# Order of the Pool engine's row scatter and second-norm statistics at the start of the attention drain

A Trainium2 kernel in raw Bass, reviewed for correctness before it was run.

## The reference

~~~python
import numpy as np
import jax
import jax.numpy as jnp
def _softmax(x, axis=-1):
    return jax.nn.softmax(x, axis=axis)
def _gelu(x):
    return jax.nn.gelu(x, approximate=True)
def _silu(x):
    return jax.nn.silu(x)
def _sigmoid(x):
    return jax.nn.sigmoid(x)
def _layernorm(x, axis=-1, eps=1e-05):
    m = jnp.mean(x, axis=axis, keepdims=True)
    v = jnp.var(x, axis=axis, keepdims=True)
    return (x - m) / jnp.sqrt(v + eps)
def _scatter_add(tgt, idx, src, axis=0):
    return tgt.at[idx].add(src)
def _segment_sum(src, seg, n):
    return jax.ops.segment_sum(src, seg, n)
kernel_name = 'mk_early_fusion_d1_tok_img1024_r4_94a5b7'
def setup_inputs(seed: int=0):
    np.random.seed(seed)
    _w = jnp.asarray
    def _rec_inputs():
        import jax
        import jax.numpy as jnp
        _rk = jax.random.key(seed)
        x = -0.00016672 + 0.999947 * jax.random.normal(jax.random.fold_in(_rk, 1), (64, 3, 96, 96), jnp.float32)
        txt = 0.00180885 + 1.15405 * jax.random.normal(jax.random.fold_in(_rk, 2), (64, 77, 256), jnp.float32)
        return (x, txt)
    x, txt = _rec_inputs()
    def _L0_tok_setup():
        import jax, jax.numpy as jnp
        import numpy as np
        PATCH = 16
        def _patchify(x, p):
            B, C, H, W = x.shape
            nh, nw = (H // p, W // p)
            x = x.reshape(B, C, nh, p, nw, p)
            x = x.transpose(0, 2, 4, 1, 3, 5)
            return x.reshape(B, nh * nw, C * p * p)
        key = jax.random.key(seed)
        k1, k2, k3, k4, k5 = jax.random.split(key, 5)
        B, C, H = (64, 3, 96)
        d_model = 256
        p = PATCH
        num_patches = (H // p) ** 2
        in_dim = p * p * C
        x = jax.random.normal(k1, (B, C, H, H), dtype=jnp.float32)
        bound = 1.0 / np.sqrt(in_dim)
        W = jax.random.uniform(k2, (d_model, in_dim), dtype=jnp.float32, minval=-bound, maxval=bound)
        b = jax.random.uniform(k3, (d_model,), dtype=jnp.float32, minval=-bound, maxval=bound)
        cls_token = jax.random.normal(k4, (1, 1, d_model), dtype=jnp.float32)
        pos_enc = jax.random.normal(k5, (1, num_patches + 1, d_model), dtype=jnp.float32)
        return {'x': x, 'W': W, 'b': b, 'cls_token': cls_token, 'pos_enc': pos_enc}
    _L0_tok_all = _L0_tok_setup()
    _L0_tok_in = {k: v for k, v in _L0_tok_all.items() if k in ('W', 'b', 'cls_token', 'pos_enc')}
    del _L0_tok_all
    def _L0_attn_setup():
        import jax, jax.numpy as jnp
        import numpy as np
        B, S, E, H = (4, 1024, 256, 16)
        D = E // H
        def _xavier(key, out_f, in_f):
            lim = float(np.sqrt(6.0 / (in_f + out_f)))
            return jax.random.uniform(key, (out_f, in_f), jnp.float32, -lim, lim)
        def _feature_map(t):
            return jax.nn.elu(t) + 1.0
        key = jax.random.key(seed)
        ks = jax.random.split(key, 9)
        x = jax.random.normal(ks[0], (B, S, E), jnp.float32)
        Wq = _xavier(ks[1], E, E)
        Wk = _xavier(ks[2], E, E)
        Wv = _xavier(ks[3], E, E)
        Wo = _xavier(ks[4], E, E)
        bq = jnp.zeros((E,), jnp.float32)
        bk = jnp.zeros((E,), jnp.float32)
        bv = jnp.zeros((E,), jnp.float32)
        bo = jnp.zeros((E,), jnp.float32)
        return {'x': x, 'Wq': Wq, 'bq': bq, 'Wk': Wk, 'bk': bk, 'Wv': Wv, 'bv': bv, 'Wo': Wo, 'bo': bo}
    _L0_attn_all = _L0_attn_setup()
    _L0_attn_in = {k: v for k, v in _L0_attn_all.items() if k in ('Wq', 'bq', 'Wk', 'bk', 'Wv', 'bv', 'Wo', 'bo')}
    del _L0_attn_all
    def _L0_ffn_setup():
        import jax, jax.numpy as jnp
        import numpy as np
        B, S, H, I, E = (2, 1024, 256, 128, 8)
        key = jax.random.key(seed)
        ks = jax.random.split(key, 5)
        scale_h = 1.0 / np.sqrt(H)
        scale_i = 1.0 / np.sqrt(I)
        return {'hidden_states': jax.random.normal(ks[0], (B, S, H), dtype=jnp.float32), 'gate_w': jax.random.normal(ks[1], (E, H), dtype=jnp.float32) * scale_h, 'w_gate': jax.random.normal(ks[2], (E, I, H), dtype=jnp.float32) * scale_h, 'w_up': jax.random.normal(ks[3], (E, I, H), dtype=jnp.float32) * scale_h, 'w_down': jax.random.normal(ks[4], (E, H, I), dtype=jnp.float32) * scale_i}
    _L0_ffn_all = _L0_ffn_setup()
    _L0_ffn_in = {k: v for k, v in _L0_ffn_all.items() if k in ('gate_w', 'w_gate', 'w_up', 'w_down')}
    del _L0_ffn_all
    return {'x': x, 'txt': txt, 'L0_tok_W': _L0_tok_in['W'], 'L0_tok_b': _L0_tok_in['b'], 'L0_tok_cls_token': _L0_tok_in['cls_token'], 'L0_tok_pos_enc': _L0_tok_in['pos_enc'], 'L0_attn_Wq': _L0_attn_in['Wq'], 'L0_attn_bq': _L0_attn_in['bq'], 'L0_attn_Wk': _L0_attn_in['Wk'], 'L0_attn_bk': _L0_attn_in['bk'], 'L0_attn_Wv': _L0_attn_in['Wv'], 'L0_attn_bv': _L0_attn_in['bv'], 'L0_attn_Wo': _L0_attn_in['Wo'], 'L0_attn_bo': _L0_attn_in['bo'], 'L0_ffn_gate_w': _L0_ffn_in['gate_w'], 'L0_ffn_w_gate': _L0_ffn_in['w_gate'], 'L0_ffn_w_up': _L0_ffn_in['w_up'], 'L0_ffn_w_down': _L0_ffn_in['w_down']}
def reference(x, txt, L0_tok_W, L0_tok_b, L0_tok_cls_token, L0_tok_pos_enc, L0_attn_Wq, L0_attn_bq, L0_attn_Wk, L0_attn_bk, L0_attn_Wv, L0_attn_bv, L0_attn_Wo, L0_attn_bo, L0_ffn_gate_w, L0_ffn_w_gate, L0_ffn_w_up, L0_ffn_w_down):
    import jax
    import jax.numpy as jnp
    def _L0_tok_ref(x, W, b, cls_token, pos_enc):
        import jax, jax.numpy as jnp
        import numpy as np
        PATCH = 16
        def _patchify(x, p):
            B, C, H, W = x.shape
            nh, nw = (H // p, W // p)
            x = x.reshape(B, C, nh, p, nw, p)
            x = x.transpose(0, 2, 4, 1, 3, 5)
            return x.reshape(B, nh * nw, C * p * p)
        B = x.shape[0]
        patches = _patchify(x, PATCH)
        proj = jnp.einsum('bnf,df->bnd', patches, W) + b
        cls = jnp.broadcast_to(cls_token, (B, 1, cls_token.shape[-1]))
        out = jnp.concatenate([cls, proj], axis=1) + pos_enc
        return out
    def _L0_attn_ref(x, Wq, bq, Wk, bk, Wv, bv, Wo, bo):
        import jax, jax.numpy as jnp
        import numpy as np
        B, S, E, H = (4, 1024, 256, 16)
        D = E // H
        def _xavier(key, out_f, in_f):
            lim = float(np.sqrt(6.0 / (in_f + out_f)))
            return jax.random.uniform(key, (out_f, in_f), jnp.float32, -lim, lim)
        def _feature_map(t):
            return jax.nn.elu(t) + 1.0
        b, s, _ = x.shape
        Q = (x @ Wq.T + bq).reshape(b, s, H, D)
        K = (x @ Wk.T + bk).reshape(b, s, H, D)
        V = (x @ Wv.T + bv).reshape(b, s, H, D)
        Q = _feature_map(Q)
        K = _feature_map(K)
        KV = jnp.einsum('bshd,bshe->bhde', K, V)
        K_sum = K.sum(axis=1)
        Z = 1.0 / (jnp.einsum('bshd,bhd->bsh', Q, K_sum) + 1e-06)
        out = jnp.einsum('bshd,bhde,bsh->bshe', Q, KV, Z)
        out = out.reshape(b, s, E)
        out = out @ Wo.T + bo
        return out
    def _L0_ffn_ref(hidden_states, gate_w, w_gate, w_up, w_down):
        import jax, jax.numpy as jnp
        import numpy as np
        B, S, H, I, E = (2, 1024, 256, 128, 8)
        b, s, h = hidden_states.shape
        x = hidden_states.reshape(-1, h)
        logits = x @ gate_w.T
        top_v = jnp.max(logits, axis=-1)
        sel = jnp.argmax(logits, axis=-1)
        rw = jax.nn.sigmoid(top_v)
        out = jnp.zeros_like(x)
        n_exp = gate_w.shape[0]
        for e in range(n_exp):
            mask = (sel == e).astype(x.dtype)
            xs = x * (rw * mask)[:, None]
            g = xs @ w_gate[e].T
            u = xs @ w_up[e].T
            out = out + u * jax.nn.silu(g) @ w_down[e].T
        return out.reshape(b, s, h)
    h = _L0_tok_ref(x, L0_tok_W, L0_tok_b, L0_tok_cls_token, L0_tok_pos_enc)
    h = jnp.concatenate([h, txt], axis=1)
    h = h + _L0_attn_ref(_layernorm(h, axis=-1), L0_attn_Wq, L0_attn_bq, L0_attn_Wk, L0_attn_bk, L0_attn_Wv, L0_attn_bv, L0_attn_Wo, L0_attn_bo)
    h = h + _L0_ffn_ref(_layernorm(h, axis=-1), L0_ffn_gate_w, L0_ffn_w_gate, L0_ffn_w_up, L0_ffn_w_down)
    return h
_drawn_inputs = setup_inputs
def setup_inputs(seed=0):
    import zlib
    import numpy as np
    out = dict(_drawn_inputs(seed))
    spreads = {'L0_attn_bq': (0.0, 2.0),
     'L0_attn_bk': (0.0, 2.0),
     'L0_attn_bv': (0.0, 0.1),
     'L0_attn_bo': (0.0, 0.1)}
    factors = {}
    for name, (base, spread) in spreads.items():
        noise = np.random.default_rng([zlib.crc32(name.encode()), seed]).standard_normal(out[name].shape)
        drawn = base * np.exp(spread * noise) if base else spread * noise
        out[name] = jnp.asarray(drawn.astype(out[name].dtype))
    for name, factor in factors.items():
        out[name] = (out[name] * factor).astype(out[name].dtype)
    return out
~~~

## The kernel before

This version passed the check below.

Parts that the change does not touch are left out, as marked.

~~~python
from contextlib import ExitStack
import numpy as np
import concourse.bass as bass
from concourse import mybir
F32 = mybir.dt.float32
F32R = mybir.dt.float32r
BF16 = mybir.dt.bfloat16
I32 = mybir.dt.int32
U32 = mybir.dt.uint32
ALU = mybir.AluOpType
ACT = mybir.ActivationFunctionType
AX_X = mybir.AxisListType.X
P = 128
IMAGES = 64
PAIRS = IMAGES // 2
PATCHES = 36
CLS_AT = PATCHES
TXT = 77
TOK = PATCHES + 1 + TXT
TOKENS = IMAGES * TOK
D = 256
KC = D // P
FEAT = 768
FC = FEAT // P
HEADS = 16
DH = D // HEADS
HPC = P // DH
KVW = P + HPC
EXPERTS = 8
INNER = 128
REGION = TOKENS + P
ROW = D + 4
SHIFT, GAIN, ID = D, D + 1, D + 2
OCT = 8
QW = 256
TILES = (TOKENS + EXPERTS * (P - 1)) // P
NO_TOKEN = 1 << 20
LN_EPS = 1e-5
Z_EPS = 1e-6
CONSTS = {
# ... lines 41 to 44 left out
class Turn:
    def __init__(self, m, c, unroll=4):
        self.m, self.c, self.unroll, self.fixed = m, c, unroll, isinstance(m, int)
        self.n = unroll * m + c
    def __add__(self, k):
# ... lines 50 to 52 left out
    def had(self, back):
        return not self.fixed or self.n - back >= 0
    def within(self, count):
        return not self.fixed or 0 <= self.n < count
    def upto(self, back=0, per=1):
        return per * (self.n - back + 1)
# ... lines 59 to 62 left out
def build(nc, x, txt, w_tok, pos, tok_b, cls, wq, bq, wkv, bkv, wo, bo, gate, wgu, wdown, ids, consts, out):
    scratch = nc.dram_tensor("sorted_rows", (EXPERTS * REGION + P, ROW), F32, kind="Internal").ap()
    with ExitStack() as ctx:
        def sb(name, shape, dt=F32, at=ctx):
            return at.enter_context(nc.sbuf_tensor(name, shape, dt))
        def parts(name, shape, at=ctx):
            return sb(name + "_hi", shape, F32R, at), sb(name + "_lo", shape, F32R, at)
        def ps(name, shape):
            return ctx.enter_context(nc.psum_tensor(name, shape, F32))
        def sem(name):
            return ctx.enter_context(nc.semaphore(name))
# ... lines 74 to 169 left out
        X_UNIT = (FC // 2) * OCT * PATCHES
# ... lines 171 to 174 left out
        GU, DOWN = KC * 2 * INNER, D
        expert_raw = rows_all[:, 0:TILES // 2, :].rearrange("p t w -> p (t w)")[:, 0:EXPERTS * (GU + DOWN)]
        RAW_PAIRS = -(-EXPERTS * (GU + DOWN) // (2 * ROW))
# ... lines 178 to 185 left out
        def is_last(p):
            return p.fixed and p.n == PAIRS - 1
        def attention_bank(p):
            return b_kvp[:, 1, :] if is_last(p) else b_gate[:, :]
# ... lines 190 to 257 left out
        chosen_ready = sem("chosen_ready")
        so_far_ready = sem("so_far_ready")
        tanh_ready = sem("tanh_ready")
        rank_done = sem("rank_done")
        place_ready = sem("place_ready")
        field_step = sem("field_step")
        scattered = [sem(f"scattered{k}") for k in range(4)]
        down_hi_ready = sem("down_hi_ready")
        down_lo_ready = sem("down_lo_ready")
        table_pe = sem("table_pe")
        table_step = sem("table_step")
        table_ready = sem("table_ready")
        tail_zeroed = sem("tail_zeroed")
        row_loaded = [sem(f"row_loaded{k}") for k in range(4)]
        xs_ready = sem("xs_ready")
        turn_x_done = sem("turn_x_done")
        xsT_hi_ready = sem("xsT_hi_ready")
        xsT_lo_ready = sem("xsT_lo_ready")
        gu_done = sem("gu_done")
        silu_ready = sem("silu_ready")
        act_ready = sem("act_ready")
        turn_a_done = sem("turn_a_done")
        actT_hi_ready = sem("actT_hi_ready")
        actT_lo_ready = sem("actT_lo_ready")
        down_done = sem("down_done")
        result_ready = sem("result_ready")
        id_copied = sem("id_copied")
        stored = [sem(f"stored{k}") for k in range(4)]
        SMALL_DMAS, WEIGHT_DMAS = 5, 5
        CONST_DMAS = len(CONSTS) + 1
        UNITS = 2 * IMAGES // OCT
        STEADY_A, STEADY_B, UNROLL_B = (2, 6), (1, 7), 8
        BEFORE_A, AFTER_A = range(0, 4 * STEADY_A[0]), range(4 * STEADY_A[1], PAIRS + 5)
        BEFORE_B, AFTER_B = range(-5, UNROLL_B * STEADY_B[0]), range(UNROLL_B * STEADY_B[1], TILES + 3)
        GU_STEP, DOWN_STEP = PAIRS - EXPERTS, PAIRS - EXPERTS // 2
        def ahead(eng, value):
            return value if isinstance(value, int) else eng.to_reg(value)
        def walk(eng, before, steady, after, step, unroll=4):
            for i in before:
                step(Turn(0, i, unroll))
            with eng.Fori(steady[0], steady[1]) as m:
                for c in range(unroll):
                    step(Turn(m, c, unroll))
            for i in after:
                step(Turn(0, i, unroll))
        def units(eng, unit, order):
            for what in order:
                if what == "steady":
                    with eng.Fori(1, UNITS // 4 - 1) as m:
                        for c in range(4):
                            unit(Turn(m, c))
                elif isinstance(what, int):
                    unit(Turn(0, what))
                else:
                    what()
        block = ctx.enter_context(nc.Block())
        @block.sync
        def _(sp):
            def load_unit(u):
                k = u.slot(4)
                if u.had(4):
                    sp.wait_ge(x_lo_ready, u.upto(4))
                sp.dma_start(x_in[:, k * X_UNIT:(k + 1) * X_UNIT], x[bass.ds(u.n, 1)]).then_inc(x_loaded[k], 16)
            def load_text(p):
                if p.had(2):
                    sp.wait_ge(mv1_ready, p.upto(2))
                sp.dma_start(rows_all[CLS_AT + 1:TOK, bass.ds(2 * p.n, 2), 0:D],
                             txt[:, bass.ds(2 * p.n, 2)]).then_inc(s_in[p.slot(2)], 16)
            W_HALF = FC // 2 * D
            sp.dma_start(w_tok_raw[:, 0:W_HALF], w_tok[:, 0:W_HALF]).then_inc(s_tokw, 16)
            load_unit(Turn(0, 0))
            sp.dma_start(w_tok_raw[:, W_HALF:], w_tok[:, W_HALF:]).then_inc(s_tokw2, 16)
            load_unit(Turn(0, 1))
            for to, what in ((pos_s, pos), (tokb_s, tok_b), (cls_s, cls), (bq_s, bq), (gate_s, gate)):
                sp.dma_start(to[:], what).then_inc(s_small, 16)
            for n in (2, 3):
                load_unit(Turn(0, n))
            for k, c in con.items():
                sp.dma_start(c[:], consts[k]).then_inc(s_const, 16)
            sp.dma_start(ids_s[:], ids).then_inc(s_const, 16)
            load_unit(Turn(0, 4))
            sp.dma_start(wkv_raw, wkv).then_inc(s_weights, 16)
            load_unit(Turn(0, 5))
            sp.dma_start(wq_raw, wq).then_inc(s_weights, 16)
            sp.dma_start(wo_raw, wo).then_inc(s_weights, 16)
            sp.dma_start(bkv_s[:], bkv.to_broadcast([TOK, 2 * D])).then_inc(s_weights, 16)
            sp.dma_start(bias_row[:], bo).then_inc(s_weights, 16)
            load_unit(Turn(0, 6))
            for n in (0, 1):
                load_text(Turn(0, n))
            load_unit(Turn(0, 7))
            with sp.Fori(2, UNITS // 4) as m:
                for c in range(4):
                    load_unit(Turn(m, c))
            for n in (2, 3):
                load_text(Turn(0, n))
            BEFORE_EXPERTS = GU_STEP // 4 - 1
            with sp.Fori(1, BEFORE_EXPERTS) as m:
                for c in range(4):
                    load_text(Turn(m, c))
            sp.wait_ge(h2_ready, RAW_PAIRS)
            for e in range(EXPERTS):
                at = e * (GU + DOWN)
                sp.dma_start(expert_raw[:, at:at + GU], wgu[:, e * GU:(e + 1) * GU]).then_inc(s_expert_w, 16)
                sp.dma_start(expert_raw[:, at + GU:at + GU + DOWN], wdown[:, e * DOWN:(e + 1) * DOWN]).then_inc(s_expert_w, 16)
            with sp.Fori(BEFORE_EXPERTS, PAIRS // 4) as m:
                for c in range(4):
                    load_text(Turn(m, c))
            sp.wait_ge(s_prep, 1)
            sp.dma_start(scratch[EXPERTS * REGION:EXPERTS * REGION + P, :], tail_rows[:]).then_inc(tail_zeroed, 16)
            sp.wait_ge(table_ready, 1)
            tail = [sp.alloc_register(f"tail{e}") for e in range(EXPERTS)]
            sp.reg_load(tail, tail_at[0:1, :])
            for e in range(EXPERTS):
                at = sp.snap(tail[e], min_val=0, max_val=EXPERTS * REGION - P)
                sp.dma_start(scratch[bass.ds(at, P), :], tail_rows[:]).then_inc(tail_zeroed, 16)
            sp.wait_ge(table_ready, 2)
            start = [sp.alloc_register(f"start{k}") for k in range(4)]
            sp.reg_load(start, slot_row[0:1, 0:4])
            sp.wait_ge(tail_zeroed, 16 * (EXPERTS + 1))
            for k in range(4):
                sp.wait_ge(scattered[k], 2 * 16 * PAIRS // 4)
            sp.wait_ge(h2_ready, PAIRS)
            sp.wait_ge(gu_lo_ready, EXPERTS)
            sp.wait_ge(down_lo_ready, EXPERTS)
            def load_tile(t, again):
                k = t.slot(4)
                if again:
                    sp.wait_ge(row_loaded[k], 16 * t.rounds(4, 4))
                at = sp.snap(start[k], min_val=0, max_val=EXPERTS * REGION)
                sp.dma_start(rows_all[:, bass.ds(t.n, 1), :], scratch[bass.ds(at, P), :]).then_inc(row_loaded[k], 16)
            for n in range(4):
                load_tile(Turn(0, n), False)
            with sp.Fori(1, TILES // 4) as m:
                sp.reg_load(start, slot_row[0:1, bass.ds(4 * m, 4)])
                for c in range(4):
                    load_tile(Turn(m, c), True)
            for k in range(4):
                sp.wait_ge(stored[k], 16 * TILES // 4)
        @block.gpsimd
        def _(pool):
            G = nc.gpsimd
            def rstd(mv, ve, to, shift, ready, chain, p, ring):
                k = p.slot(ring)
                until = ahead(pool, p.upto())
                pool.wait_ge(s_prep, 1)
                pool.wait_ge(ready, until)
                G.tensor_scalar(ve[:, 0, :], mv[:, k, :, 1], LN_EPS, None, ALU.add).then_inc(chain, 1)
                G.tensor_scalar(ve[:, 1, :], mv[:, k, :, 0], -1.0, None, ALU.mult).then_inc(chain, 1)
                pool.wait_ge(chain, p.upto(1, 4) + 2)
                G.tensor_tensor(to[:, k, :], ve[:, 0, :], half_neg[0:TOK, :], ALU.pow).then_inc(chain, 1)
                pool.wait_ge(chain, p.upto(1, 4) + 3)
                G.tensor_tensor(shift[:, k, :], ve[:, 1, :], to[:, k, :], ALU.mult).then_inc(chain, 1)
            def scatter(p):
                k = p.slot(4)
                until = ahead(pool, p.upto())
                pool.wait_ge(s_prep, 1)
                pool.wait_ge(tanh_ready, until)
                G.tensor_scalar(route_w[:], tanh_top[:, p.slot(2), :], 1.0, 0.5, ALU.add, ALU.mult).then_inc(field_step, 1)
                G.tensor_copy(rows[:, k, :, ID].bitcast(I32), ids_s[:, bass.ds(2 * p.n, 2)]).then_inc(field_step, 1)
                pool.wait_ge(field_step, p.upto(1, 5) + 1)
                G.tensor_tensor(rows[:, k, :, GAIN], route_w[:], rstd2[:, k, :], ALU.mult).then_inc(field_step, 1)
                G.tensor_tensor(rows[:, k, :, SHIFT], route_w[:], shift2[:, k, :], ALU.mult).then_inc(field_step, 1)
                until = ahead(pool, p.upto())
                pool.wait_ge(s_prep, 1)
                pool.wait_ge(place_ready, until)
                G.tensor_copy(place[:, k, :], place_f[:, k, :]).then_inc(field_step, 1)
                until = ahead(pool, p.upto(0, 5))
                pool.wait_ge(s_prep, 1)
                pool.wait_ge(field_step, until)
                for b in range(2):
                    G.indirect_dma_start(
                        out=scratch[0:EXPERTS * REGION, :],
                        out_offset=bass.IndirectOffsetOnAxis(ap=place[:, k, b:b + 1], axis=0),
                        in_=rows[:, k, b, :], in_offset=None).then_inc(scattered[k], 16)
            def step(i):
                if (i - 4).within(PAIRS):
                    p = i - 4
                    pool.wait_ge(chosen_ready, p.upto())
                    if p.had(1):
                        pool.wait_ge(rank_done, p.upto(1))
                    G.tensor_tensor(so_far[0:TOK, (p + 1).slot(2)], so_far[0:TOK, p.slot(2)], chosen[:, p.slot(2)],
                                    ALU.add).then_inc(so_far_ready, 1)
                if (i + 3).within(PAIRS):
                    p = i + 3
                    until = ahead(pool, p.upto(1))
                    pool.wait_ge(s_prep, 1)
                    if p.had(1):
                        pool.wait_ge(back_done, until)
                    G.tensor_copy(tokT[:, :, :, 0:PATCHES], tokT_all[:, :, bass.ds(2 * p.n, 2), :]).then_inc(tokT_ready, 1)
                if (i + 2).within(PAIRS):
                    rstd(mv1, ve1, rstd1, shift1, mv1_ready, rstd1_step, i + 2, 2)
                if i.within(PAIRS):
                    p = i
                    until, until2 = ahead(pool, p.upto()), ahead(pool, p.upto(1))
                    pool.wait_ge(s_prep, 1)
                    pool.wait_ge(kv_parts, until)
                    if p.had(1):
                        pool.wait_ge(kvm_done, until2)
                    G.tensor_tensor(k_sb[:], k_exp[:], k_relu[:], ALU.add).then_inc(k_ready, 1)
                if (i - 2).within(PAIRS):
                    rstd(mv2, ve2, rstd2, shift2, mv2_ready, rstd2_step, i - 2, 4)
                if (i - 4).within(PAIRS):
                    scatter(i - 4)
                if i.fixed and GU_STEP <= i.n < PAIRS:
                    e = i.n - GU_STEP
                    at = e * (GU + DOWN)
                    pool.wait_ge(gu_hi_ready, e + 1)
                    G.tensor_tensor(wgu_lo[:, e].rearrange("p k d -> p (k d)"), expert_raw[:, at:at + GU],
                                    wgu_hi[:, e].rearrange("p k d -> p (k d)").bitcast(F32), ALU.subtract).then_inc(gu_lo_ready, 1)
            pool.wait_ge(s_prep, 1)
            pool.wait_ge(patches_ready, 1)
            step(Turn(0, -3))
            pool.wait_ge(s_weights, 16 * WEIGHT_DMAS)
            left = bias_row
            for r in range(3):
                G.tensor_copy(bias_part[:, r, :], left[:]).then_inc(s_bias_chain, 1)
                if r < 2:
                    pool.wait_ge(s_bias_chain, 2 * r + 1)
                    G.tensor_tensor(bias_left[:], left[:], bias_part[:, r, :], ALU.subtract).then_inc(s_bias_chain, 1)
                    pool.wait_ge(s_bias_chain, 2 * r + 2)
                left = bias_left
            step(Turn(0, -2))
            for n, (lo, raw, hi) in enumerate(((wq_lo, wq_raw, wq_hi), (wo_lo, wo_raw, wo_hi))):
                pool.wait_ge(w_hi, 4 + n)
                G.tensor_tensor(lo[:].rearrange("p k d -> p (k d)"), raw, hi[:].rearrange("p k d -> p (k d)").bitcast(F32),
                                ALU.subtract).then_inc(w_lo2, 1)
            step(Turn(0, -1))
            pool.wait_ge(s_const, 16 * CONST_DMAS)
            pool.wait_ge(s_posb, 2)
            pool.wait_ge(patches_ready, IMAGES // OCT)
            walk(pool, BEFORE_A, STEADY_A, AFTER_A, step)
            def tile_step(j):
                if (j - 1).within(TILES):
                    t = j - 1
                    until, until2 = ahead(pool, 16 * t.rounds(4)), ahead(pool, 16 * t.rounds(4, 4))
                    pool.wait_ge(s_prep, 1)
                    pool.wait_ge(row_loaded[t.slot(4)], until)
                    if t.had(4):
                        pool.wait_ge(stored[t.slot(4)], until2)
                    G.tensor_copy(result_id[:, t.slot(4):t.slot(4) + 1],
                                  rows_all[:, bass.ds(t.n, 1), ID].bitcast(I32)).then_inc(id_copied, 1)
                if (j - 2).within(TILES):
                    t = j - 2
                    k = t.slot(4)
                    until = ahead(pool, t.upto())
                    pool.wait_ge(s_prep, 1)
                    pool.wait_ge(id_copied, until)
                    pool.wait_ge(result_ready, until)
                    G.indirect_dma_start(
                        out=out, out_offset=bass.IndirectOffsetOnAxis(ap=result_id[:, k:k + 1], axis=0),
                        in_=result[:, k, :], in_offset=None,
                        bounds_check=TOKENS - 1, oob_is_err=False).then_inc(stored[k], 16)
            walk(pool, BEFORE_B, STEADY_B, AFTER_B, tile_step, UNROLL_B)
        @block.scalar
        def _(act):
            S = nc.scalar
            def unit(u):
                k = u.slot(4)
                act.wait_ge(x_loaded[k], 16 * u.rounds(4))
                if u.had(2):
                    act.wait_ge(unit_done, u.upto(2))
                S.copy(xp_hi[:, u.slot(2)].rearrange("p f n -> p (f n)"), x_in[:, k * X_UNIT:(k + 1) * X_UNIT]).then_inc(x_hi_ready, 1)
            def turned(bank):
                return bank[:, 0:4 * TOK].rearrange("p (k t) -> p k t", k=KC)
            def down_high(n):
                act.wait_ge(back_done, PAIRS)
                for e in (2 * n - 2, 2 * n - 1):
                    at = e * (GU + DOWN) + GU
                    last = S.copy(wdown_hi[:, e], expert_raw[:, at:at + DOWN])
                last.then_inc(down_hi_ready, 2)
            def attention_high(p):
                act.wait_ge(turn_attn_done, p.upto())
                if p.had(1):
                    act.wait_ge(wo_done, p.upto(1))
                S.copy(attnT_hi[:], turned(attention_bank(p))).then_inc(attnT_hi_ready, 1)
            def step(i):
                if (i - 4).within(PAIRS):
                    p = i - 4
                    act.wait_ge(top_ready, p.upto())
                    if p.had(2):
                        act.wait_ge(field_step, p.upto(2, 5))
                    S.activation(tanh_top[:, p.slot(2), :], top[:, p.slot(2), :], ACT.Tanh, scale=0.5).then_inc(tanh_ready, 1)
                if (i + 1).within(PAIRS):
                    p = i + 1
                    act.wait_ge(turn_done, p.upto())
                    if p.had(2):
                        act.wait_ge(q_done, p.upto(2))
                    S.copy(xnT_hi[:, p.slot(2), :, 0:2 * TOK], turned(b_turn)).then_inc(xnT_hi_ready, 1)
                if (i - 2).within(PAIRS) and not (i.fixed and i.n == PAIRS + 1):
                    attention_high(i - 2)
                if (i - 3).within(PAIRS):
                    p = i - 3
                    k = p.slot(4)
                    act.wait_ge(rstd2_step, p.upto(0, 4))
                    if p.had(1):
                        act.wait_ge(turn2_done, p.upto(1))
                    for b in range(2):
                        last = S.activation(xn2[:, b, :], rows[:, k, b, 0:D], ACT.Identity,
                                            bias=shift2[:, k, b:b + 1], scale=rstd2[:, k, b:b + 1])
                    last.then_inc(xn2_ready, 1)
                if i.fixed and GU_STEP <= i.n < PAIRS:
                    e = i.n - GU_STEP
                    act.wait_ge(s_expert_w, 32 * EXPERTS)
                    at = e * (GU + DOWN)
                    S.copy(wgu_hi[:, e].rearrange("p k d -> p (k d)"), expert_raw[:, at:at + GU]).then_inc(gu_hi_ready, 1)
                if i.fixed and DOWN_STEP < i.n < PAIRS:
                    down_high(i.n - DOWN_STEP)
                if i.fixed and i.n == PAIRS:
                    attention_high(i - 1)
                if i.within(PAIRS):
                    p = i
                    act.wait_ge(k_in_ready, p.upto())
                    if p.had(1):
                        act.wait_ge(k_ready, p.upto(1))
                    S.activation(k_neg[:], k_in[:], ACT.Relu, scale=-1.0).then_inc(k_neg_ready, 1)
                    S.activation(k_relu[:], k_in[:], ACT.Relu).then_inc(k_in_used, 1)
                    act.wait_ge(k_neg_ready, p.upto())
                    S.activation(k_exp[:], k_neg[:], ACT.Exp, scale=-1.0).then_inc(kv_parts, 1)
                if (i + 2).within(PAIRS):
                    p = i + 2
                    until, until2 = ahead(act, p.upto(0, 4)), ahead(act, p.upto(1))
                    act.wait_ge(s_small, 16)
                    act.wait_ge(rstd1_step, until)
                    if p.had(1):
                        act.wait_ge(turn_done, until2)
                    for b in range(2):
                        last = S.activation(xn[:, b, :], rows_all[0:TOK, bass.ds(2 * p.n + b, 1), 0:D], ACT.Identity,
                                            bias=shift1[:, p.slot(2), b:b + 1], scale=rstd1[:, p.slot(2), b:b + 1])
                    last.then_inc(xn_ready, 1)
                if (i - 3).within(PAIRS):
                    p = i - 3
                    act.wait_ge(turn2_done, p.upto())
                    if p.had(1):
                        act.wait_ge(gate_done, p.upto(1))
                    S.copy(xn2T[:], turned(b_turn)).then_inc(xn2T_ready, 1)
                if i.fixed and i.n == PAIRS:
                    down_high(i.n - DOWN_STEP)
                if i.within(PAIRS):
                    p = i
                    act.wait_ge(q_done, p.upto())
                    if p.had(1):
                        act.wait_ge(q_ready, p.upto(1))
                    for c in range(KC):
                        at = b_qo[:, c * QW:c * QW + 2 * TOK]
                        S.activation(q_exp[:, c, :], at, ACT.Exp, bias=bq_s[:, c:c + 1])
                        last = S.activation(q_relu[:, c, :], at, ACT.Relu, bias=bq_s[:, c:c + 1])
                    last.then_inc(q_parts, 1)
                if (i + 3).within(PAIRS):
                    p = i + 3
                    until = ahead(act, p.upto())
                    act.wait_ge(s_small, 16)
                    act.wait_ge(back_done, until)
                    S.activation(rows_all[0:PATCHES + 1, bass.ds(2 * p.n, 2), 0:D],
                                 b_tok[0:PATCHES + 1, :].rearrange("p (b d) -> p b d", b=2), ACT.Copy).then_inc(h_ready, 1)
            def w_tok_part(h, arrived):
                half, at = slice(h * FC // 2, (h + 1) * FC // 2), slice(h * FC // 2 * D, (h + 1) * FC // 2 * D)
                act.wait_ge(arrived, 16)
                S.copy(w_tok_hi[:, half].rearrange("p f d -> p (f d)"), w_tok_raw[:, at]).then_inc(w_hi, 1)
            def weights(hi, raw, wait=False):
                if wait:
                    act.wait_ge(s_weights, 16 * WEIGHT_DMAS)
                S.copy(hi[:].rearrange("p k d -> p (k d)"), raw).then_inc(w_hi, 1)
            def bias_rows():
                act.wait_ge(s_bias_chain, 5)
                for r in range(3):
                    act.dma_start(bias3[r:r + 1, :], bias_part[:, r, :]).then_inc(s_bias_dma, 16)
                act.wait_ge(s_small, 16 * SMALL_DMAS)
            units(act, unit, [
                lambda: w_tok_part(0, s_tokw), 0, lambda: w_tok_part(1, s_tokw2), 1,
                2, 3, lambda: weights(wkv_hi, wkv_raw, True), "steady", lambda: step(Turn(0, -3)),
                12, lambda: weights(wq_hi, wq_raw), bias_rows, 13, lambda: weights(wo_hi, wo_raw),
                14, lambda: step(Turn(0, -2)), 15, lambda: step(Turn(0, -1))])
            walk(act, BEFORE_A, STEADY_A, AFTER_A, step)
            S.activation(silu_ahead[:], bq_s[:, 0:1], ACT.Silu)
            def tile_step(j):
                if j.within(TILES):
                    t = j
                    act.wait_ge(gu_done, t.upto())
                    S.activation(silu_g[:, t.slot(2)], b_tile(b_gu, t, INNER), ACT.Silu).then_inc(silu_ready, 1)
                if (j + 2).within(TILES):
                    t = j + 2
                    act.wait_ge(turn_x_done, t.upto())
                    S.copy(xsT_hi[:, t.slot(4)], b_tile(b_x, t, KC * P).rearrange("p (k t) -> p k t", k=KC)).then_inc(xsT_hi_ready, 1)
                if (j - 1).within(TILES):
                    t = j - 1
                    act.wait_ge(turn_a_done, t.upto())
                    if t.had(2):
                        act.wait_ge(down_done, t.upto(2))
                    S.copy(actT_hi[:, t.slot(2)], b_tile(b_a, t, P)).then_inc(actT_hi_ready, 1)
                if (j + 4).within(TILES):
                    t = j + 4
                    until = ahead(act, t.upto())
                    act.wait_ge(s_small, 16)
                    act.wait_ge(affine_ready, until)
                    S.activation(xs[:, t.slot(4)], rows_all[:, bass.ds(t.n, 1), 0:D], ACT.Identity,
                                 bias=affine[:, t.slot(4), 0:1], scale=affine[:, t.slot(4), 1:2]).then_inc(xs_ready, 1)
            walk(act, BEFORE_B, STEADY_B, AFTER_B, tile_step, UNROLL_B)
        @block.vector
        def _(dve):
            V = nc.vector
            def low(to, whole, high):
                return V.tensor_tensor(to, whole, high.bitcast(F32), ALU.subtract)
# ... lines 661 to 695 left out
            def unit(u):
                k = u.slot(4)
                dve.wait_ge(x_hi_ready, u.upto())
                low(xp_lo[:, u.slot(2)].rearrange("p f n -> p (f n)"), x_in[:, k * X_UNIT:(k + 1) * X_UNIT],
                    xp_hi[:, u.slot(2)].rearrange("p f n -> p (f n)")).then_inc(x_lo_ready, 1)
                if u.c % 2 == 0 and u.had(2):
                    patches_out(2 * u.m + u.c // 2 - 1, (u.c // 2 - 1) % 2)
            def wkv_part():
# ... lines 704 to 769 left out
            def step(i):
                starting = i.fixed and i.n < 0
                if (i - 4).within(PAIRS):
                    p = i - 4
# ... lines 774 to 783 left out
                if (i - 1).within(PAIRS):
# ... lines 785 to 790 left out
                    V.tensor_tensor(kv_sb[:].rearrange("p b k w -> p (b k) w"),
                                    b_att[:, :, 0:KC * KVW].rearrange("p b (k w) -> p b k w", k=KC),
                                    mask[:].rearrange("p (a w) -> p a w", a=1).to_broadcast([P, 2 * KC, KVW]),
                                    ALU.mult).then_inc(kv_ready, 1)
                if (i + 1).within(PAIRS) and not starting:
                    tokens_low(i + 1)
                if (i - 2).within(PAIRS) and not (i.fixed and i.n == PAIRS + 1):
                    attention_low(i - 2)
                if (i - 4).within(PAIRS):
# ... lines 800 to 809 left out
                if (i + 2).within(PAIRS):
                    stats_1(i + 2)
                if (i + 1).within(PAIRS) and starting:
                    tokens_low(i + 1)
                if i.within(PAIRS):
# ... lines 815 to 827 left out
                    last.then_inc(v_ready, 1)
                draining = i.fixed and i.n >= PAIRS
                if draining and (i - 1).within(PAIRS):
                    attention(i - 1)
                if draining and (i - 4).within(PAIRS):
                    places(i - 4)
                if (i - 2).within(PAIRS):
                    residual(i - 2)
                    if i.fixed and i.n == PAIRS:
                        attention_low(i - 1)
                    stats_2(i - 2)
                if not draining and (i - 4).within(PAIRS):
                    places(i - 4)
                if not draining and (i - 1).within(PAIRS):
                    attention(i - 1)
                if i.fixed and DOWN_STEP < i.n <= PAIRS:
                    down_parts(i.n - DOWN_STEP)
            def down_parts(n):
# ... lines 846 to 913 left out
        def _(pe):
            T = nc.tensor
# ... lines 916 to 920 left out
            def unit(u):
                if u.fixed and u.n < 2:
                    pe.wait_ge(w_lo, u.n + 1)
                pe.wait_ge(x_lo_ready, u.upto())
                if u.c % 2 == 0 and u.had(4):
                    pe.wait_ge(patches_ready, 2 * u.m + u.c // 2 - 1)
                for c, bank in enumerate((b_kvp, b_att)):
# ... lines 928 to 933 left out
            def turn_attention(p):
                pe.wait_ge(attn_ready, p.upto())
                if not is_last(p):
                    if p.had(2):
                        pe.wait_ge(ranked_ready, p.upto(2))
# ... lines 939 to 956 left out
            def step(i):
                if (i - 1).within(PAIRS):
                    p = i - 1
                    pe.wait_ge(k_ready, p.upto())
                    pe.wait_ge(v_ready, p.upto())
                    if not p.had(1):
                        pe.wait_ge(room_ready, 1)
                    if p.had(1):
# ... lines 965 to 970 left out
                if (i + 1).within(PAIRS):
# ... lines 972 to 981 left out
                    last.then_inc(turn_done, 1)
                if (i - 2).within(PAIRS) and not (i.fixed and i.n == PAIRS + 1):
                    turn_attention(i - 2)
                draining = i.fixed and i.n >= PAIRS
                if draining and (i - 1).within(PAIRS):
                    apply(i - 1)
                if i.within(PAIRS):
# ... lines 989 to 998 left out
                if (i - 2).within(PAIRS):
# ... lines 1000 to 1012 left out
                    last.then_inc(wo_done, 1)
                if i.fixed and i.n == PAIRS:
                    turn_attention(i - 1)
                if not draining and (i - 1).within(PAIRS):
                    apply(i - 1)
                if (i - 4).within(PAIRS):
# ... lines 1019 to 1071 left out
                if (i - 3).within(PAIRS):
                    p = i - 3
                    pe.wait_ge(xn2T_ready, p.upto())
                    if (p + 1).within(PAIRS) and not is_last(p + 1):
                        pe.wait_ge(attnT_lo_ready, p.upto(-1))
                    else:
# ... lines 1078 to 1112 left out
            def tile_step(j):
                if j.slot(UNROLL_B) == 0 and j.had(0):
                    if j.had(UNROLL_B):
                        for k in (UNROLL_B - 2, UNROLL_B - 1):
# ... lines 1117 to 1146 left out
def constants():
# ... lines 1148 to 1154 left out
    return {
# ... lines 1156 to 1158 left out
        "c_weight8": np.tile((EXPERTS - e).astype(f), (TOK, 1)),
# ... lines 1160 to 1168 left out
def kernel(**inputs):
# ... lines 1170 to 1201 left out
    for name, a in layout.items():
        a = _np.ascontiguousarray(a)
        arrays[f"in_{name}"] = a
        args[name] = nc.dram_tensor(f"in_{name}", a.shape, _mybir.dt.from_np(a.dtype), kind="ExternalInput").ap()
    out = nc.dram_tensor("out_0", (TOKENS, D), _mybir.dt.float32, kind="ExternalOutput").ap()
# ... lines 1207 to 1211 left out
~~~

## The change

When the attention pipeline starts to drain, at step `PAIRS`, the vector engine already produces the places of pair `i - 4` before the second-norm statistics of pair `i - 2`. The Pool engine is given the same order for that one step: it writes the routing fields and issues the two indirect DMAs of pair 28 first, and only then computes the reciprocal deviation of pair 30. The scatter can then leave while the residual and statistics of pair 30 are still being computed. All other steps keep their order.

~~~diff
--- before.py
+++ after.py
@@ -454,11 +454,14 @@
                     pool.wait_ge(kv_parts, until)
                     if p.had(1):
                         pool.wait_ge(kvm_done, until2)
                     G.tensor_tensor(k_sb[:], k_exp[:], k_relu[:], ALU.add).then_inc(k_ready, 1)
+                first_scatter = i.fixed and i.n == PAIRS
+                if first_scatter:
+                    scatter(i - 4)
                 if (i - 2).within(PAIRS):
                     rstd(mv2, ve2, rstd2, shift2, mv2_ready, rstd2_step, i - 2, 4)
-                if (i - 4).within(PAIRS):
+                if (i - 4).within(PAIRS) and not first_scatter:
                     scatter(i - 4)
                 if i.fixed and GU_STEP <= i.n < PAIRS:
                     e = i.n - GU_STEP
                     at = e * (GU + DOWN)
~~~

## The check

The check is the build for the chip, then a run in the instruction-level simulator with its race detector on. The run must end, and the outputs must be finite and agree with the reference within bounds. The ways it can end:

A. it passes
B. a data race: two accesses to the same memory (SBUF, PSUM or DRAM) that nothing orders, a PSUM bank conflict among them
C. a semaphore race: a wait that different increments can meet, or an increment or clear that is not ordered with a wait and can change what the wait sees
D. deadlock or hang: instructions wait on each other for ever, whether the build finds the cycle, the simulator stops, or the run times out
E. NaN or inf turns up in an output or on the way
F. wrong values: finite, but they differ from the reference by more than the check allows
G. a read of memory that was never written or still holds another tile's data, or an access out of bounds
H. the build refuses the kernel: no space, an operand or instruction that the hardware rules do not allow, or a check of the builder such as low-precision accumulation
I. the chip stops the program with an error

## The review, before the run

**Which trip changes.** `PAIRS` is 32 and `AFTER_A` is `range(24, 37)`, so step 32 is unrolled with a fixed `Turn`. `first_scatter = i.fixed and i.n == PAIRS` is false in the `Fori` body and in every other fixed step. The new order at step 32 is `so_far` add(28), scatter(28), rstd(30). Step 33 stays add(29), rstd(31), scatter(29). The second condition has `not first_scatter`, so each pair is scattered exactly once. `field_step` still ends at 5 × 32, and each `scattered[k]` still receives 16 increments of 16.

**Deadlock.** scatter(28) waits for `tanh_ready` ≥ 29, `place_ready` ≥ 29 and its own `field_step` counts.
- On the vector engine, `if draining and (i - 4).within(PAIRS): places(i - 4)` stands before `residual(i - 2)` and `stats_2(i - 2)`. places(28) therefore precedes the `mv2_ready` increment that rstd(30) waits for.
- The old order already blocked Pool on that later event. Nothing before stats_2(30) can need a Pool instruction after add(28).
- On ACT, tanh(28) opens step 32. It needs `field_step` ≥ 135, which scatter(26) supplied. xn2(29), later in that step, needs `rstd2_step` ≥ 120, which Pool step 31 supplied. xn2(30), the consumer of rstd(30), is in ACT step 33. There is no cycle.

**Semaphore counts.** `rstd2_step` is incremented only by the rstd2 calls and `field_step` only by scatters. The order within each is unchanged, so `p.upto(1, 4) + 2` (122 for pair 30) and `p.upto(1, 5) + 1` (141 for pair 28) still name the same instructions.

**Ring slots.** scatter(28) uses slot 0 of `rows`, `rstd2`, `shift2` and `place`. rstd(30) writes slot 2 of `rstd2` and `shift2`. They do not overlap. rstd(28), which filled slot 0, ran at step 30, and later own-engine waits separate it from scatter(28). scatter(30) reads slot 2 at step 34, after scatter(29) has waited for its own later increments. `tanh_top` slot 0 and `route_w` are used as before. The fields at columns D to D+2 do not touch the `0:D` that ACT reads.

**`so_far`.** add(28), scatter(28), rstd(30), add(29) still leaves Pool waits between successive adds, so the read of the previous sum stays ordered.

**Least trusted place: `ve2`.** It has no ring. The last instruction of rstd(30) reads `ve[:, 1, :]`, and rstd waits only for the first three increments of its chain. The second `tensor_scalar` of rstd(31) overwrites `ve[:, 1, :]`. Formerly scatter(28) and its wait for `field_step` ≥ 145 lay between them. Now only add(29) does, with waits on `chosen_ready` ≥ 30 and `rank_done` ≥ 29, followed by `mv2_ready` ≥ 32. In the code shown, none of these clearly depends on `rstd2_step` reaching 124: ACT consumes that in step 33 for xn2(30), and its use by turn2(30) in PE lies in omitted lines.

What remains is a write after a read on one in-order engine, over the same partitions. The Trainium skill's "GPSIMD Engine Reference" says each Q7 core works on its own 16 partitions and starts the next instruction after finishing its share of the last; the danger it names is reading partitions another core wrote. Here each core finishes its read before its own overwrite, so the values are safe. A race detector that demands a completed wait even for same-engine write-after-read would object. The explicit same-engine waits visible here all guard reads of fresh writes, so they do not settle that rule. The overwrite of `ve[:, 0, :]` is closed by the wait for increment 3.

**Numerics, shapes, build.** No operand, shape or dtype changes. The same instructions run on the same data, and no new allocation or uninitialised read appears.

Chances: A 0.70, B 0.20, C 0.02, D 0.04, E 0.005, F 0.015, G 0.01, H 0.005, I 0.005.

Forecast: A

## The result

The version failed with a data race.

~~~text
RaceCondition: Single-core race (core 0)
WRITE(ve2) without proper synchronization with prior op READ(ve2) which is Pool instruction #568, but this WRITE is only synchronized with Pool instructions through #567.
Prior Instruction I-1489 :  PL TensorTensor wait:S[rstd2_step]>=123 out=[dt.float32@shift2_set+4:[[8, 114], [1, 2]]] in=[dt.float32@ve2_set+2:[[4, 114], [1, 2]], dt.float32@rstd2_set+4:[[8, 114], [1, 2]]] op=AluOpType.mult  update:S[rstd2_step]++1
Current Instruction I-1496 :  PL TensorScalarPtr out=[dt.float32@ve2_set+2:[[4, 114], [1, 2]]] in=[dt.float32@mv2_set+12:[[16, 114], [2, 2]], -1] op0=AluOpType.mult reverse0=False op1=AluOpType.bypass reverse1=False apply_transpose=False is_tensor_scalar_addr=False is_scalar_tensor_tensor=False is_tensor_tensor_scan=False negate_second_output=False  update:S[rstd2_step]++1
~~~

## The repair

A later version passed the same check. Against the failing version:

~~~diff
--- before.py
+++ after.py
@@ -393,21 +393,23 @@
                 for c in range(4):
                     load_tile(Turn(m, c), True)
             for k in range(4):
                 sp.wait_ge(stored[k], 16 * TILES // 4)
         @block.gpsimd
         def _(pool):
             G = nc.gpsimd
             def rstd(mv, ve, to, shift, ready, chain, p, ring):
                 k = p.slot(ring)
-                until = ahead(pool, p.upto())
+                until, until2 = ahead(pool, p.upto()), ahead(pool, p.upto(1, 4))
                 pool.wait_ge(s_prep, 1)
                 pool.wait_ge(ready, until)
+                if p.had(1):
+                    pool.wait_ge(chain, until2)
                 G.tensor_scalar(ve[:, 0, :], mv[:, k, :, 1], LN_EPS, None, ALU.add).then_inc(chain, 1)
                 G.tensor_scalar(ve[:, 1, :], mv[:, k, :, 0], -1.0, None, ALU.mult).then_inc(chain, 1)
                 pool.wait_ge(chain, p.upto(1, 4) + 2)
                 G.tensor_tensor(to[:, k, :], ve[:, 0, :], half_neg[0:TOK, :], ALU.pow).then_inc(chain, 1)
                 pool.wait_ge(chain, p.upto(1, 4) + 3)
                 G.tensor_tensor(shift[:, k, :], ve[:, 1, :], to[:, k, :], ALU.mult).then_inc(chain, 1)
             def scatter(p):
                 k = p.slot(4)
                 until = ahead(pool, p.upto())
~~~

## Why

**The place.** The message names `ve2`, which is `ve` inside the `rstd` calls for the second norm. The prior instruction waits for `rstd2_step` ≥ 123. That is `p.upto(1, 4) + 3` with p = 30, and its output offset of 4 in `shift2` is slot 2 of rows two wide, which is pair 30 again. It is the last line of `rstd`: `G.tensor_tensor(shift[:, k, :], ve[:, 1, :], to[:, k, :], ALU.mult).then_inc(chain, 1)`.

The current instruction reads `mv2` at offset 12, which is slot 3, so it belongs to pair 31. It is `G.tensor_scalar(ve[:, 1, :], mv[:, k, :, 0], -1.0, None, ALU.mult).then_inc(chain, 1)`. Both touch `ve2` at offset 2, the half `ve[:, 1, :]`. `ve` has no ring, so every pair uses the same bytes.

**Why nothing orders them.** `rstd` waits on its chain up to increment 3 of the pair. Before the next call writes `ve`, it does not wait for increment 4, the one the last reader of `ve[:, 1, :]` makes. The message says the same thing: the write is ordered only through #567, and the read is #568. The pow, increment 3, is the Pool operation directly before that read in the code, so #567 fits it. The overwrite of `ve[:, 0, :]` is therefore covered, because its reader is the pow.

**What covered it before.** In the old step 32 the Pool order was add(28), rstd(30), scatter(28), and step 33 went on with add(29), rstd(31). scatter(28) waits for `field_step` ≥ 141 and then ≥ 145. Those increments come from Pool instructions issued after the last read of pair 30. Waiting for them ordered everything up to that read, although the semaphore was meant for other data.

The change moved scatter(28) in front of rstd(30). In step 33, scatter(29) still follows rstd(31). Step 33 is also past the last `rstd1` and `k_sb` work, so between the two rstd calls only add(29) remains. The waits there are `chosen_ready` ≥ 30, `rank_done` ≥ 29, `mv2_ready` ≥ 32 and `s_prep`. By the message, none of them carries the order past #567.

Earlier trips are safe because a scatter, or the chain waits of the `rstd1` call, lies between successive second-norm calls.

**The repair.** The cure is `if p.had(1):` with `pool.wait_ge(chain, until2)`, where `until2` is `ahead(pool, p.upto(1, 4))`. For pair 31 this is 4 × 31 = 124, exactly the increment of the last read of pair 30. The wait stands before both writes of `ve`.

`rstd` now guards its own scratch buffer whatever is placed between two calls. In the checker's terms it is a real ordering of the two accesses, not a way around the detector. The guard `p.had(1)` only skips the first pair, which has no predecessor. `ahead` is how this code puts a wait value into a register inside a loop.

The same line also runs for `ve1`, where no race was reported. The new Pool order at step 32 is kept and the later version passed, so the reorder passes the check once `ve` has its own wait. Putting the old order back would also do, since the version before the change passed.

**Not settled.** The run stopped at this report, so whether the output of the failing version would have been right is not run.

## On a chip

Probably no harm on a chip. The Trainium skill's "GPSIMD Engine Reference" says each Q7 core works on its own 16 partitions and starts the next instruction once its share of the last is finished, and here the read and the overwrite cover the same partitions. The hazard that page names is a read of partitions another core wrote; nothing shown measures this write after read on hardware.

## The review in hindsight

The review named the cause and chose another letter. It picked out `ve2`, the last read of rstd(30), the overwrite by the second `tensor_scalar` of rstd(31), and the lost cover of `field_step` ≥ 145. It also rightly cleared `ve[:, 0, :]`, which agrees with the #567 in the message.

What went wrong is that "Here each core finishes its read before its own overwrite, so the values are safe", which nothing in the run contradicts, was allowed to decide the forecast. That answers what the hardware would compute. The check runs a race detector, and its letter B asks whether anything orders the two accesses.

The review had already found that no visible wait clearly reaches increment 4. It then held it likelier that the detector takes program order on one engine as enough, with the remark that the visible same-engine waits "all guard reads of fresh writes, so they do not settle that rule". With the rule open and the order missing, 0.20 for B was too low. The shortest test was in its own arithmetic: list the waits between the two rstd calls and ask which of them implies `rstd2_step` ≥ 124.

## What to carry to other kernels

When instructions are reordered on one engine, list for each moved block the waits inside it and ask which other buffers those waits happened to protect. For a scratch buffer without a ring, check which wait orders the next write after the last reader, whether on that reader's own increment or on one that follows it, also when reader and writer run on the same engine: this race detector does not accept program order on Pool for a write after a read. Check unrolled drain steps separately, because the work that separated two uses in the steady loop may already have ended there.
